# A change to a kernel

A Trainium2 kernel in raw Bass for eight cores. Each change is traced through the code before it is run; then its result is given, and at the end why.

## The inputs

From the reference program:

~~~python
kernel_name = 'mk_seq_postln_d1_jaxref_1024_3ed59e'
def setup_inputs(seed: int = 0):
    np.random.seed(seed)
    _w = jnp.asarray
    def _L0_attn_setup():
        import jax, jax.numpy as jnp
        import numpy as np
        import math
        D_MODEL = 1024
        N_HEADS = 16
        HEAD_DIM = D_MODEL // N_HEADS
        ROT_DIM = min(32, D_MODEL // 4)
        def _xavier(key, fan_in, fan_out):
            lim = math.sqrt(6.0 / (fan_in + fan_out))
            return jax.random.uniform(key, (fan_in, fan_out), jnp.float32, -lim, lim)
        key = jax.random.key(seed)
        ks = jax.random.split(key, 6)
        x = jax.random.normal(ks[0], (2, 2048, D_MODEL), jnp.float32)
        Wq = _xavier(ks[1], D_MODEL, D_MODEL)
        Wk = _xavier(ks[2], D_MODEL, D_MODEL)
        Wv = _xavier(ks[3], D_MODEL, D_MODEL)
        Wr = _xavier(ks[4], D_MODEL, N_HEADS * ROT_DIM)
        Wo = _xavier(ks[5], D_MODEL, D_MODEL)
        z = jnp.zeros((D_MODEL,), jnp.float32)
        zr = jnp.zeros((N_HEADS * ROT_DIM,), jnp.float32)
        return {'x': x, 'Wq': Wq, 'bq': z, 'Wk': Wk, 'bk': z, 'Wv': Wv, 'bv': z, 'Wr': Wr, 'br': zr, 'Wo': Wo, 'bo': z}
    _L0_attn_in = _L0_attn_setup()
    def _L0_ffn_setup():
        import jax, jax.numpy as jnp
        import numpy as np
        B, S, D, O, E, K = (4, 2048, 1024, 1024, 8, 2)
        key = jax.random.key(seed)
        ks = jax.random.split(key, 5)
        scale_in = 1.0 / np.sqrt(D)
        x = jax.random.normal(ks[0], (B, S, D), dtype=jnp.float32)
        gate_w = jax.random.uniform(ks[1], (E, D), jnp.float32, -scale_in, scale_in)
        gate_b = jax.random.uniform(ks[2], (E,), jnp.float32, -scale_in, scale_in)
        expert_w = jax.random.uniform(ks[3], (E, D, O), jnp.float32, -scale_in, scale_in)
        expert_b = jax.random.uniform(ks[4], (E, O), jnp.float32, -scale_in, scale_in)
        return {'x': x, 'gate_w': gate_w, 'gate_b': gate_b, 'expert_w': expert_w, 'expert_b': expert_b}
    _L0_ffn_in = _L0_ffn_setup()
    _d = {
        "L0_attn_x": _L0_attn_in["x"],
        "L0_attn_Wq": _L0_attn_in["Wq"],
        "L0_attn_bq": _L0_attn_in["bq"],
        "L0_attn_Wk": _L0_attn_in["Wk"],
        "L0_attn_bk": _L0_attn_in["bk"],
        "L0_attn_Wv": _L0_attn_in["Wv"],
        "L0_attn_bv": _L0_attn_in["bv"],
        "L0_attn_Wr": _L0_attn_in["Wr"],
        "L0_attn_br": _L0_attn_in["br"],
        "L0_attn_Wo": _L0_attn_in["Wo"],
        "L0_attn_bo": _L0_attn_in["bo"],
        "L0_ffn_gate_w": _L0_ffn_in["gate_w"],
        "L0_ffn_gate_b": _L0_ffn_in["gate_b"],
        "L0_ffn_expert_w": _L0_ffn_in["expert_w"],
        "L0_ffn_expert_b": _L0_ffn_in["expert_b"],
    }
    _x0 = _d["L0_attn_x"]
    _d["L0_attn_x"] = jax.random.normal(jax.random.fold_in(jax.random.key(seed), 1), (4, 4096, 1024), dtype=_x0.dtype)
    del _x0
    return _d
~~~

## The kernel

This version passes the check below. Parts that the changes do not touch are left out, as marked.

~~~python
import math
import numpy as np
from contextlib import ExitStack
import concourse.bass as bass
import concourse.mybir as mybir
from concourse.bass_utils import run_bass_kernel_spmd
F32 = mybir.dt.float32
BF16 = mybir.dt.bfloat16
U32 = mybir.dt.uint32
AF = mybir.ActivationFunctionType
ALU = mybir.AluOpType
AX = mybir.AxisListType
B, S, D = 4, 4096, 1024
H, DH, DR = 16, 64, 32
DC = DH + DR
SCALE = 1.0 / math.sqrt(DC)
E = 8
SQ = S // 2
# ... lines 19 to 21 left out
NTC = SQ // 128
# ... lines 23 to 28 left out
KQV = V1 + VL
NCST = 328
NT = 39
def declare(nc):
# ... lines 33 to 39 left out
    t["out"] = nc.dram_tensor("out", [SQ, D], F32, kind="ExternalOutput")
    t["ks"] = nc.dram_tensor("ks", [D, 2 * S], BF16)
    t["rs"] = nc.dram_tensor("rs", [H * DR, 2 * S], BF16)
    t["qs"] = nc.dram_tensor("qs", [D, 2 * SQ], BF16)
    t["nk"] = nc.dram_tensor("nk", [H, S // 2], BF16)
# ... lines 45 to 51 stand in the diff
    def __init__(self, nc, st):
        self.nc, self.st = nc, st
    def sb(self, name, shape, dt=F32):
        return self.st.enter_context(self.nc.sbuf_tensor(name, shape, dt))
    def ps(self, name, shape):
        return self.st.enter_context(self.nc.psum_tensor(name, shape, F32))
    def sem(self, name):
        return self.st.enter_context(self.nc.semaphore(name))
# ... lines 60 to 63 left out
            "c1024": m.sb("c1024", [128, 1]), "ceps": m.sb("ceps", [128, 1]),
            "czero": m.sb("czero", [128, 1]), "cneg": m.sb("cneg", [128, 1]),
            "cone": m.sb("cone", [128, 1]), "cn30": m.sb("cn30", [128, 1])}
def phase1(nc, t, c, ao, kqv0, s_vst, s_head0):
# ... lines 68 to 71 left out
    with ExitStack() as st:
# ... lines 73 to 105 left out
        s_xh, s_xl = m.sem("s_xh"), m.sem("s_xl")
# ... lines 107 to 126 left out
        def bias(kind, co):
# ... lines 128 to 132 left out
        with nc.Block() as blk:
            @blk.tensor
            def _(e):
# ... lines 136 to 141 left out
                def norms(gt, ic):
                    k = first_ev(gt) + ic
                    kind = chunks(gt)[ic][0]
                    e.wait_ge(s_sq, k + 1)
                    if ic == 0:
                        e.wait_ge(s_em, 3)
                        if gt > 0:
                            e.wait_ge(s_mk, gt)
                    col = ic if kind != "q" else ic - 12
                    em = emat[:, col * 128:col * 128 + 128]
                    sq = sqb[k % 4][:, :]
                    if kind == "k":
                        e.matmul(nk_ps[:, :], em, sq, start=(ic == 0), stop=False).then_inc(s_nk, 1)
                    elif kind == "r":
                        if gt < NQ:
                            if ic == 8 and gt > 0:
                                e.wait_ge(s_nqs, gt)
                            e.matmul(nq_ps[:, :], em, sq, start=(ic == 8), stop=False)
                        e.matmul(nk_ps[:, :], em, sq, start=False, stop=(ic == 11)).then_inc(s_nk, 1)
                    else:
                        mm = e.matmul(nq_ps[:, :], em, sq, start=False, stop=(ic == 19))
                        mm.then_inc(s_nk, 1)
# ... lines 164 to 195 left out
            def _(e):
# ... lines 197 to 214 left out
                for gt in range(NKV):
                    cl = chunks(gt)
                    for (ic, (kind, co)) in enumerate(cl):
# ... lines 218 to 224 left out
                        if kind != "v":
# ... lines 226 to 228 left out
                            e.activation(ev[k % 4][:, 0:512], ps, AF.Identity,
                                         bias=bias(kind, co)).then_inc(s_eh, 1)
                            if k >= 4:
                                e.wait_ge(s_nk, k - 3)
                            e.activation(sqb[k % 4][:, :], ps, AF.Square,
                                         bias=bias(kind, co)).then_inc(s_sq, 1)
# ... lines 235 to 249 left out
            def _(e):
# ... lines 251 to 305 left out
            def _(e):
# ... lines 307 to 380 left out
            def _(e):
# ... lines 382 to 426 left out
def phase2(nc, t, c, ao, kqv0, s_wo, s_a0, s_vst, s_head0):
# ... lines 428 to 432 left out
    with ExitStack() as st:
# ... lines 434 to 441 left out
        rec = m.sb("rec", [128, 8])
# ... lines 443 to 452 left out
        with nc.Block() as blk:
            @blk.sync
            def _(e):
# ... lines 456 to 475 left out
            def _(e):
# ... lines 477 to 534 left out
            def _(e):
# ... lines 536 to 547 left out
                for it in range(NIT):
# ... lines 549 to 553 left out
                    e.activation(p32[it % NP][:, :], sc_ps[it % 2][:, :], AF.Exp,
                                 scale=SCALE).then_inc(s2e, 1)
# ... lines 556 to 563 left out
            def _(e):
                def normalise(bi):
# ... lines 566 to 571 left out
                    t3 = tot[:, :].rearrange("p (q d) -> p q d", q=8, d=DH)
                    e.tensor_add(t3, o3[:, :, 0:DH], o3[:, :, DH + 1:VW]).then_inc(s2nr, 1)
                    e.wait_ge(s2nr, 2 * bi + 2)
                    dst = ao[:, qb * 8 * D:(qb + 1) * 8 * D].rearrange("p (q d) -> p q d", q=8, d=D)
                    r3 = rec[:, :].rearrange("p (q o) -> p q o", q=8, o=1).to_broadcast([128, 8, DH])
                    e.tensor_mul(t3, t3, r3).then_inc(s2nm, 1)
# ... lines 578 to 581 left out
                    e.tensor_add(dst[:, :, hh * DH:hh * DH + DH], t3, b3).then_inc(s2no, 1)
                for it in range(0, NIT, 2):
# ... lines 584 to 595 left out
                    if it == NIT - 12:
                        e.wait_ge(s2ah, 1)
                        e.tensor_sub(a0row[:, D:2 * D], ao[:, 0:D], a0row[:, 0:D]).then_inc(s2al, 1)
# ... lines 599 to 605 stand in the diff
        cst = m.sb("cst_sb", [128, NCST])
        triu = m.sb("triu", [128, 128], BF16)
        wring = m.sb("wring", [128, 4 * 8192], BF16)
        whalf = [kqv0[:, 0:8192], kqv0[:, 8192:16384]] + [wring[:, i * 8192:(i + 1) * 8192] for i in range(4)]
        aT = [kqv0[:, 18432:20480], wring[:, 0:2048], wring[:, 2048:4096]]
# ... lines 611 to 617 left out
        xrow = [m.sb(f"xrow{i}", [128, 2 * D], BF16) for i in range(2)]
        xT2 = kqv0[:, 16384:16384 + 4 * D]
        xT = [xT2[:, i * 2 * D:(i + 1) * 2 * D] for i in range(2)]
        ysb2 = m.sb("ysb", [128, 2 * D])
        ysb = [ysb2[:, i * D:(i + 1) * D] for i in range(2)]
# ... lines 623 to 628 left out
        st6 = [m.sb(f"st6{i}", [128, 16]) for i in range(2)]
# ... lines 630 to 638 left out
        wcmp = ysb2[:, 1280:1280 + 7 * (NT + 1)]
        wexp = m.sb("wexp", [128, NT + 1])
        wsame = m.sb("wsame", [128, NT])
        wrow = m.sb("wrow", [128, NT])
# ... lines 643 to 650 stand in the diff
        tok_i = m.sb("tok_i", [128, NCOL], U32)
# ... lines 652 to 657 stand in the diff
        def inner(x, n, k):
            return x.rearrange("p (t o) -> p t o", t=n, o=1).to_broadcast([128, n, k])
        def outer(x, n, k):
# ... lines 661 to 672 stand in the diff
        s_xq = [m.sem("s_xq0"), m.sem("s_xq1")]
        s_ta = [m.sem(f"s_ta{i}") for i in range(3)]
        s_ht = [m.sem("s_ht0"), m.sem("s_ht1")]
        s_xb, s_ah, s_al, s_y, s_s1 = m.sem("s_xb"), m.sem("s_ah"), m.sem("s_al"), m.sem("s_y"), m.sem("s_s1")
        s_sq, s_ln, s_rc, s_sd, s_h1 = m.sem("s_sq"), m.sem("s_ln"), m.sem("s_rc"), m.sem("s_sd"), m.sem("s_h1")
# ... lines 678 to 706 stand in the diff
                e.dma_start(cst[:, :], t["cst"][:, :]).then_inc(s_cst, 16)
                e.dma_start(gw_f[:, :], t["gw_fm"][:, :]).then_inc(s_cst, 16)
# ... lines 709 to 714 left out
                def turn_attn(tc):
                    e.wait_ge(s_al, tc)
                    if tc >= 3:
                        e.wait_ge(s_y, 2 * tc - 4)
# ... lines 719 to 726 stand in the diff
                                          ).then_inc(s_ht[tc % 2], 16)
                own_rows(0)
# ... lines 729 to 737 left out
                h1_out(NTC - 1)
                e.wait_ge(s_y, 2 * NTC)
# ... lines 740 to 758 stand in the diff
                                         bass.IndirectOffsetOnAxis(ap=widx[:, j:j + 1], axis=0),
                                         bounds_check=wlast, oob_is_err=False
                                         ).then_inc(s_w[2 * b + ot], 16)
                def bias_rows(i):
                    j, b = tile_of(i), buffer_of(i)
                    e.indirect_dma_start(ebt[b][:, :], None, t["eb"][:, :],
                                         bass.IndirectOffsetOnAxis(ap=eidx[:, j:j + 1], axis=0),
                                         bounds_check=elast, oob_is_err=False
# ... lines 767 to 793 stand in the diff
                token_rows(0)
# ... lines 795 to 837 stand in the diff
                    o = ot * 8192 + j * 1024 + hl * 512
                    return kqv0[:, o:o + 512]
# ... lines 840 to 845 left out
                def project(tc):
                    for ot in range(2):
# ... lines 848 to 855 left out
                        split_product(bk[2 + slot % 3][:, :],
                                      lambda j: a[:, j * 128:j * 128 + 128],
                                      lambda j: a[:, D + j * 128:D + j * 128 + 128],
                                      lambda j: wo(ot, 0, j), lambda j: wo(ot, 1, j)).then_inc(s_y, 1)
# ... lines 860 to 878 left out
                e.wait_ge(s_mb, 1)
                e.wait_ge(s_tri, 1)
                e.wait_ge(s_lg, NTC)
# ... lines 882 to 886 left out
                mm.then_inc(s_rk, 1)
                for k in range(32):
                    if k % 16 == 0:
                        e.wait_ge(s_ab, 4 * (k // 16 + 1))
                    mm = e.matmul(bk[6][:, 0:2 * NCOL], amat[:, k, :], bmat[:, k, :],
# ... lines 892 to 899 stand in the diff
                        for j in range(8):
                            o = hl * D + j * 128
                            tp = e.transpose(out[:, j * 128:j * 128 + 128],
                                             xrow[i % 2][:, o:o + 128], c["idb"][:, :])
                        tp.then_inc(sem, 1)
                e.wait_ge(s_tok, 1)
                gather_transposes(0)
                for i in range(NT):
# ... lines 908 to 910 left out
                    for ot in range(2):
# ... lines 912 to 914 left out
                        if ot == 0:
                            e.wait_ge(s_xtl, i + 1)
                            e.wait_ge(s_xth, i + 1)
                        if q >= 4:
                            e.wait_ge(s_ye, q - 3)
                        split_product(bk[q % 4][:, :],
# ... lines 921 to 923 left out
                                      lambda j: w[:, j * 1024 + 512:j * 1024 + 1024]).then_inc(s_ym, 1)
            @blk.scalar
            def _(e):
                def attn_hi(tc):
                    if tc >= 3:
                        e.wait_ge(s_ta[(tc - 2) % 3], a_turned(tc - 2))
                    e.copy(arow[tc % 2][:, 0:D], ao[:, tc * D:(tc + 1) * D]).then_inc(s_ah, 1)
# ... lines 931 to 937 stand in the diff
                e.copy(gw_h[:, :], gw_f[:, :]).then_inc(s_gwh, 1)
                attn_hi(1)
                attn_hi(2)
                for tc in range(NTC):
# ... lines 942 to 946 left out
                    e.activation(sq3, s1b[tc % 2], AF.Square, accum_out=st3[tc % 2][:, 2:3]).then_inc(s_sq, 1)
                    e.wait_ge(s_rc, tc + 1)
                    e.activation(st3[tc % 2][:, 7:8], st3[tc % 2][:, 6:7], AF.Sqrt).then_inc(s_sd, 1)
# ... lines 950 to 980 stand in the diff
                    e.wait_ge(s_ah, tc)
                    e.tensor_sub(arow[tc % 2][:, D:2 * D], ao[:, tc * D:(tc + 1) * D],
                                 arow[tc % 2][:, 0:D]).then_inc(s_al, 1)
                def logits_out(tc):
                    e.wait_ge(s_lgm, tc + 1)
                    e.tensor_add(lg[:, tc * 8:tc * 8 + 8], bk[7][:, 0:8], gb_b[:, :]).then_inc(s_lg, 1)
                def stats(sv, s_step, n):
                    e.tensor_scalar(sv[:, 3:4], sv[:, 0:1], sv[:, 1:2], c["c1024"][:, :], op0=ALU.add,
                                    op1=ALU.mult).then_inc(s_step, 1)
                    e.wait_ge(s_step, n + 1)
                    e.tensor_mul(sv[:, 4:5], sv[:, 3:4], sv[:, 3:4]).then_inc(s_step, 1)
                    e.wait_ge(s_step, n + 2)
                    e.scalar_tensor_tensor(sv[:, 5:6], sv[:, 2:3], c["c1024"][:, :], sv[:, 4:5], op0=ALU.mult,
                                           op1=ALU.subtract).then_inc(s_step, 1)
                    e.wait_ge(s_step, n + 3)
                    e.tensor_add(sv[:, 4:5], sv[:, 5:6], c["ceps"][:, :]).then_inc(s_step, 1)
# ... lines 997 to 1002 left out
                for tc in range(NTC):
                    sv = st3[tc % 2]
                    if tc + 3 < NTC:
                        attn_lo(tc + 3)
                    for ot in range(2):
# ... lines 1008 to 1012 left out
                        e.scalar_tensor_tensor(s1b[tc % 2][:, o], bk[2 + (2 + 2 * tc + ot) % 3][:, :],
                                               c["czero"][:, :], xq[tc % 2][:, o], op0=ALU.add, op1=ALU.add,
                                               accum_out=sv[:, ot:ot + 1]).then_inc(s_s1, 1)
# ... lines 1016 to 1074 left out
                sl3 = t3(slots[:, :])
# ... lines 1076 to 1081 left out
                e.tensor_scalar(colf[:, :], slots[:, :], 1.0 / 128.0, -0.498, op0=ALU.mult,
                                op1=ALU.add).then_inc(s_rt, 1)
                e.wait_ge(s_rt, 23)
                e.tensor_scalar(colf[:, :], colf[:, :], 12582912.0, -12582912.0, op0=ALU.add,
                                op1=ALU.add).then_inc(s_rt, 1)
                e.wait_ge(s_rt, 24)
                e.scalar_tensor_tensor(rowf[:, :], colf[:, :], -128.0, slots[:, :], op0=ALU.mult,
                                       op1=ALU.add).then_inc(s_rt, 1)
                e.wait_ge(s_rt, 25)
                for h in range(2):
                    k = slice(16 * h, 16 * h + 16)
                    b = bmat[:, k, :]
                    e.tensor_tensor(amat[:, k, :], outer(IO, 16, 128), inner(rowf[:, k], 16, 128),
                                    ALU.is_equal).then_inc(s_ab, 1)
                    e.tensor_tensor(b[:, :, 0:NCOL], outer(IO[:, 0:NCOL], 16, NCOL), inner(colf[:, k], 16, NCOL),
                                    ALU.is_equal).then_inc(s_ab, 1)
                    e.wait_ge(s_ab, 4 * h + 2)
                    e.tensor_scalar(b[:, :, NCOL:2 * NCOL], b[:, :, 0:NCOL], PI, None,
                                    op0=ALU.mult).then_inc(s_ab, 1)
                    e.wait_ge(s_ab, 4 * h + 3)
                    e.tensor_tensor(b[:, :, 0:NCOL], b[:, :, 0:NCOL], inner(TCV[:, k], 16, NCOL),
# ... lines 1103 to 1141 stand in the diff
                    if ot == 0:
# ... lines 1143 to 1195 stand in the diff
    with ExitStack() as g:
        c = consts(nc, g)
        with ExitStack() as p:
            m = Mem(nc, p)
            ao = m.sb("ao", [128, NTC * D])
            kqv0 = m.sb("kqv0", [128, KQV], BF16)
# ... lines 1202 to 1206 left out
def constants():
    p = np.arange(128, dtype=np.float32)[:, None]
    own = np.where(np.isin(np.arange(NT), (12, 24)), 0, 4096)
# ... lines 1210 to 1216 stand in the diff
    ws = {k: np.ascontiguousarray(np.asarray(v, dtype=np.float32))
          for (k, v) in inputs.items() if k != "L0_attn_x"}
    ident = np.eye(128, dtype=np.float32)
    b_fm = np.ascontiguousarray(np.concatenate(
# ... lines 1221 to 1226 left out
    for core in range(8):
        b, half = core // 2, core % 2
        own = xs[b, half * SQ:(half + 1) * SQ]
# ... lines 1230 to 1241 left out
    for core in range(8):
# ... lines 1243 to 1245 left out
~~~

## The check

Each version is built for the chip and then run in the instruction-level simulator with its race detector on. The run must end, and the outputs must be finite and agree with the reference within bounds. A version can fail by a data race, a semaphore race, a deadlock, NaN or inf, wrong values, a read of memory that it has not written, or a refusal by the build. The simulator fills memory that was never written with NaN and refuses most reads of bytes that still belong to an earlier tile.

## Change 1, to the kernel above

~~~diff
--- before.py
+++ after.py
@@ -45,7 +45,8 @@
     t["nq"] = nc.dram_tensor("nq", [H, SQ], BF16)
     t["vscr"] = nc.dram_tensor("vscr", [128, H, VL], BF16)
     t["wsp"] = [nc.dram_tensor(f"wsp{i}", [(E + 1) * 128, 8 * D], BF16) for i in range(2)]
-    t["h1s"] = nc.dram_tensor("h1s", [SQ, 2 * D], BF16)
+    t["h1s"] = nc.dram_tensor("h1s", [SQ, D], F32)
+    t["rec"] = nc.dram_tensor("recd", [128 * 33, 4], F32)
     t["ysc"] = nc.dram_tensor("ysc", [NT * 128, D], F32)
     return t
 class Mem:
@@ -599,7 +600,7 @@
                 normalise(H * NB - 1)
 def phase34(nc, t, c, ao, kqv0, s_wo, s_a0):
     START = (0, 12, 24)
-    FIRST = 35 * 128
+    SHIFT = (32, 35)
     NCOL = NT
     with ExitStack() as st:
         m = Mem(nc, st)
@@ -643,8 +644,12 @@
         widx = m.sb("widx", [128, NT], U32)
         eidx = m.sb("eidx", [128, NT], U32)
         slots = m.sb("slots", [128, 32])
-        slot_i = m.sb("slot_i", [128, 32], U32)
-        late_i = m.sb("late_i", [128, 32], U32)
+        recs = m.sb("recs", [128, 33 * 4])
+        rect = m.sb("rect", [128, NT * 4])
+        recu, rectu = recs[:, :].bitcast(U32), rect[:, :].bitcast(U32)
+        ridx = m.sb("ridx", [128, NCOL], U32)
+        ordf = m.sb("ordf", [128, 64])
+        nlate = m.sb("nlate", [128, 48])
         colf = m.sb("colf", [128, 32])
         rowf = m.sb("rowf", [128, 32])
         tokf = m.sb("tokf", [128, NCOL])
@@ -652,6 +657,10 @@
         gts = m.sb("gts", [128, 48])
         amat = xT2.rearrange("p (k r) -> p k r", k=32, r=128)
         bmat = ysb2[:, :].bitcast(BF16)[:, 0:32 * 2 * NCOL].rearrange("p (k r) -> p k r", k=32, r=2 * NCOL)
+        xf = [ao[:, i * D:(i + 1) * D] for i in range(5)]
+        prow = [ao[:, (5 + i) * D:(6 + i) * D] for i in range(2)]
+        zo = [ao[:, (7 + i) * D:(8 + i) * D] for i in range(3)]
+        junk = ao[:, 10 * D:11 * D]
         bk = [m.ps(f"bank{i}", [128, 512]) for i in range(8)]
         def t3(x, n=16):
             return x.rearrange("p (t e) -> p t e", t=n)
@@ -661,12 +670,16 @@
             return x.rearrange("p (o e) -> p o e", o=1, e=k).to_broadcast([128, n, k])
         IO, W8, J128, LT = cst[:, 0:128], cst[:, 128:136], cst[:, 136:152], cst[:, 152:216]
         IOX, OWN, PI, TCV = cst[:, 216:256], cst[:, 256:295], cst[:, 295:296], cst[:, 296:328]
+        order = sorted(range(NT), key=lambda j: 3 * j - SHIFT[0] * (j >= START[1]) - SHIFT[1] * (j >= START[2]))
         def tile_of(i):
-            return START[i % 3] + i // 3 if i < 36 else i
+            return order[i]
         def buffer_of(i):
-            return i % 3 if i < 36 else 2
+            return min(order[i] // 12, 2)
         def turn_of(i):
-            return i // 3 if i < 36 else i - 24
+            return order[i] - START[buffer_of(i)]
+        def follower(i):
+            j = order[i] + 1
+            return None if j >= NT or j in START else order.index(j)
         s_cst, s_tri = m.sem("s_cst"), m.sem("s_tri")
         s_gwh, s_gwl = m.sem("s_gwh"), m.sem("s_gwl")
         s_bo = m.sem("s_bo")
@@ -678,29 +691,32 @@
         s_hi, s_lo = m.sem("s_hi"), m.sem("s_lo")
         s_hd = [m.sem("s_hd0"), m.sem("s_hd1")]
         s_lgm, s_lg = m.sem("s_lgm"), m.sem("s_lg")
-        s_rt, s_mb, s_rk, s_wx, s_sl, s_ab, s_tb, s_tok = (
-            m.sem("s_rt"), m.sem("s_mb"), m.sem("s_rk"), m.sem("s_wx"), m.sem("s_sl"), m.sem("s_ab"),
+        s_rt, s_mb, s_rk, s_wx, s_rec, s_ab, s_tb, s_tok = (
+            m.sem("s_rt"), m.sem("s_mb"), m.sem("s_rk"), m.sem("s_wx"), m.sem("s_rec"), m.sem("s_ab"),
             m.sem("s_tb"), m.sem("s_tok"))
         s_gd, s_gx, s_g = m.sem("s_gd"), m.sem("s_gx"), m.sem("s_g")
-        s_xr = [m.sem(f"s_xr{i}") for i in range(2)]
-        s_pre, s_nm, s_cm = m.sem("s_pre"), m.sem("s_nm"), m.sem("s_cm")
+        s_xr = [m.sem(f"s_xr{i}") for i in range(4)]
+        s_xh, s_xl, s_rd = m.sem("s_xh"), m.sem("s_xl"), m.sem("s_rd")
+        s_pre, s_nm = m.sem("s_pre"), m.sem("s_nm")
         s_w = [m.sem(f"s_w{i}") for i in range(6)]
         s_eb = [m.sem(f"s_eb{i}") for i in range(3)]
         s_xp, s_lq, s_xth, s_xtl = m.sem("s_xp"), m.sem("s_lq"), m.sem("s_xth"), m.sem("s_xtl")
         s_ym, s_ye = m.sem("s_ym"), m.sem("s_ye")
         s_yd = [m.sem(f"s_yd{i}") for i in range(2)]
-        s_yg = [m.sem(f"s_yg{i}") for i in range(12)]
+        s_rg = [m.sem("s_rg0"), m.sem("s_rg1")]
+        s_pg = [m.sem("s_pg0"), m.sem("s_pg1")]
+        s_od = [m.sem(f"s_od{i}") for i in range(3)]
         s_ca, s_cb, s_cq, s_cl, s_cr, s_cs, s_co = (
             m.sem("s_ca"), m.sem("s_cb"), m.sem("s_cq"), m.sem("s_cl"), m.sem("s_cr"), m.sem("s_cs"),
             m.sem("s_co"))
-        s_cd = [m.sem(f"s_cd{i}") for i in range(12)]
-        y1 = [kqv0[:, i * 2048:(i + 1) * 2048].bitcast(F32) for i in range(8)] + [
-            wring[:, i * 2048:(i + 1) * 2048].bitcast(F32) for i in range(8, 12)]
-        y2 = [wring[:, i * 2048:(i + 1) * 2048].bitcast(F32) for i in list(range(8)) + list(range(12, 16))]
         def a_turned(tc):
             return 16 * (tc // 3 + (tc % 3 > 0))
         def y_landed(n):
             return 16 * (n // 2 + 1)
+        def pair_landed(n):
+            return 16 * ((n + 1) // 2)
+        def out_landed(n):
+            return 16 * ((n + 2) // 3)
         with nc.Block() as blk:
             @blk.sync
             def _(e):
@@ -719,8 +735,10 @@
                     e.dma_start_transpose(aT[tc % 3].rearrange("p (j t) -> p j t", j=16, t=128), arow[tc % 2]
                                           ).then_inc(s_ta[tc % 3], 16)
                 def h1_out(tc):
+                    e.wait_ge(s_h1, tc + 1)
+                    e.dma_start(t["h1s"][tc * 128:(tc + 1) * 128, :], ao[:, tc * D:(tc + 1) * D]
+                                ).then_inc(s_hd[tc % 2], 16)
                     e.wait_ge(s_lo, tc + 1)
-                    e.dma_start(t["h1s"][tc * 128:(tc + 1) * 128, :], xrow[tc % 2][:, :]).then_inc(s_hd[tc % 2], 16)
                     if tc >= 2:
                         e.wait_ge(s_lgm, tc - 1)
                     e.dma_start_transpose(hT[tc % 2].rearrange("p (j t) -> p j t", j=16, t=128), xrow[tc % 2][:, :]
@@ -740,19 +758,16 @@
                 for ot in range(2):
                     e.dma_start(whalf[ot], t["wsp"][ot][0:128, :]).then_inc(s_pre, 16)
                 e.dma_start(ebt[0][:, :], t["eb"][0:1, :].to_broadcast([128, D])).then_inc(s_pre, 16)
+                e.wait_ge(s_rec, 10)
+                e.dma_start(t["rec"].rearrange("(p v) c -> p (v c)", p=128, v=33), recs[:, :]).then_inc(s_rd, 16)
                 for i in range(NT):
                     j = tile_of(i)
                     e.wait_ge(s_ye, 2 * i + 2)
                     e.dma_start(t["ysc"][j * 128:(j + 1) * 128, :], ysb[i % 2]).then_inc(s_yd[i % 2], 16)
-                for tc in range(NTC):
-                    e.wait_ge(s_co, tc + 1)
-                    e.dma_start(t["out"][tc * 128:(tc + 1) * 128, :], y1[tc % 12]).then_inc(s_cd[tc % 12], 16)
-                for i in range(12):
-                    e.wait_ge(s_cd[i], 32 if i < NTC - 12 else 16)
             @blk.gpsimd
             def _(e):
                 wlast, elast = e.to_reg(E * 128 - 1), e.to_reg(E - 1)
-                early, ylast = e.to_reg(FIRST - 1), e.to_reg(NT * 128 - 1)
+                ylast, olast = e.to_reg(NT * 128 - 1), e.to_reg(SQ - 1)
                 def weight_half(i, ot):
                     j, b = tile_of(i), buffer_of(i)
                     e.indirect_dma_start(whalf[2 * b + ot], None, t["wsp"][ot][:, :],
@@ -767,27 +782,42 @@
                                          ).then_inc(s_eb[b], 16)
                 def token_rows(n):
                     j = tile_of(n)
-                    e.indirect_dma_start(xrow[n % 2][:, :], None, t["h1s"][:, :],
+                    if n >= 4:
+                        e.wait_ge(s_xl, n - 3)
+                    if n >= 6:
+                        e.wait_ge(s_ca, n - 5)
+                    e.indirect_dma_start(xf[n % 5], None, t["h1s"][:, :],
                                          bass.IndirectOffsetOnAxis(ap=tok_i[:, j:j + 1], axis=0)
-                                         ).then_inc(s_xr[n % 2], 16)
+                                         ).then_inc(s_xr[n % 4], 16)
+                def record_rows(n):
+                    j = tile_of(n)
+                    e.indirect_dma_start(rect[:, 4 * n:4 * n + 4], None, t["rec"][:, :],
+                                         bass.IndirectOffsetOnAxis(ap=ridx[:, j:j + 1], axis=0)
+                                         ).then_inc(s_rg[n % 2], 16)
+                def other_rows(n):
+                    e.wait_ge(s_rg[n % 2], pair_landed(n))
+                    e.wait_ge(s_yd[(n - 1) % 2], y_landed(n - 1))
+                    if n >= 2:
+                        e.wait_ge(s_yd[n % 2], y_landed(n - 2))
+                    if n >= 3:
+                        e.wait_ge(s_cb, 2 * (n - 2))
+                    e.indirect_dma_start(prow[n % 2], None, t["ysc"][:, :],
+                                         bass.IndirectOffsetOnAxis(ap=rectu[:, 4 * n:4 * n + 1], axis=0),
+                                         bounds_check=ylast, oob_is_err=False).then_inc(s_pg[n % 2], 16)
+                def out_rows(n):
+                    e.wait_ge(s_co, n)
+                    if n >= 2:
+                        e.wait_ge(s_od[(n - 1) % 3], out_landed(n - 1))
+                    e.indirect_dma_start(t["out"][:, :],
+                                         bass.IndirectOffsetOnAxis(ap=rectu[:, 4 * n + 1:4 * n + 2], axis=0),
+                                         zo[n % 3], None, bounds_check=olast, oob_is_err=False
+                                         ).then_inc(s_od[n % 3], 16)
                 e.wait_ge(s_cst, 48)
                 e.tensor_scalar(triu[:, :], IO, PI, None, op0=ALU.is_gt).then_inc(s_tri, 1)
                 e.wait_ge(s_bo, 16)
                 for tc in range(NTC):
                     e.wait_ge(s_xq[tc % 2], 16 * (tc // 2 + 1))
                     e.tensor_add(xq[tc % 2], xq[tc % 2], bo_b).then_inc(s_xb, 1)
-                def choice_rows(tc, idx, last, rows):
-                    for (k, dst) in ((0, y1), (1, y2)):
-                        e.indirect_dma_start(dst[tc % 12], None, t["ysc"][0:rows, :],
-                                             bass.IndirectOffsetOnAxis(
-                                                 ap=idx[:, 2 * tc + k:2 * tc + k + 1], axis=0),
-                                             bounds_check=last, oob_is_err=False).then_inc(s_yg[tc % 12], 16)
-                def next_weights(i):
-                    for ot in range(2):
-                        e.wait_ge(s_ym, 2 * i - 5 + ot)
-                        weight_half(i, ot)
-                    e.wait_ge(s_ye, 2 * i - 4)
-                    bias_rows(i)
                 e.wait_ge(s_hd[0], 16 * (NTC // 2))
                 e.wait_ge(s_hd[1], 16 * (NTC // 2))
                 e.wait_ge(s_tok, 1)
@@ -795,43 +825,34 @@
                 token_rows(1)
                 e.wait_ge(s_wx, 2)
                 e.wait_ge(s_pre, 48)
-                for i in range(3):
-                    if i == 2:
-                        e.wait_ge(s_lq, 1)
+                for i in (0, 2, 3):
+                    if i == 3:
                         token_rows(2)
                     weight_half(i, 0)
                     weight_half(i, 1)
                     bias_rows(i)
-                for i in range(NT - 3):
-                    e.wait_ge(s_lq, i + 2)
-                    token_rows(i + 3)
-                    if i < 33:
-                        next_weights(i + 3)
-                e.wait_ge(s_sl, 2)
-                e.wait_ge(s_yd[0], y_landed(34))
-                e.wait_ge(s_yd[1], y_landed(33))
-                tc = 0
-                for i in (36, 37, 38):
-                    e.wait_ge(s_ym, 2 * i - 1)
-                    weight_half(i, 0)
-                    for _ in range(2 + i % 2):
-                        choice_rows(tc, slot_i, early, FIRST)
-                        tc += 1
-                    e.wait_ge(s_ym, 2 * i)
-                    weight_half(i, 1)
-                    e.wait_ge(s_ye, 2 * i)
-                    bias_rows(i)
-                choice_rows(tc, slot_i, early, FIRST)
-                for n in range(NT - 2, NT):
-                    e.wait_ge(s_yd[n % 2], y_landed(n))
-                for tc in range(8):
-                    e.wait_ge(s_yg[tc], 32)
-                    choice_rows(tc, late_i, ylast, NT * 128)
-                for tc in range(8, NTC):
-                    if tc >= 12:
-                        e.wait_ge(s_cd[tc % 12], 16)
-                        e.wait_ge(s_cb, 2 * (tc - 11))
-                    choice_rows(tc, slot_i, ylast, NT * 128)
+                e.wait_ge(s_tok, 2)
+                e.wait_ge(s_rd, 16)
+                for i in range(NT):
+                    if i + 3 < NT:
+                        token_rows(i + 3)
+                    if i + 1 < NT:
+                        record_rows(i + 1)
+                    if follower(i) is not None:
+                        e.wait_ge(s_ym, 2 * i + 1)
+                        weight_half(follower(i), 0)
+                    if i >= 1:
+                        other_rows(i)
+                    if follower(i) is not None:
+                        e.wait_ge(s_ym, 2 * i + 2)
+                        weight_half(follower(i), 1)
+                        e.wait_ge(s_ye, 2 * i + 2)
+                        bias_rows(follower(i))
+                    if i >= 2:
+                        out_rows(i - 1)
+                out_rows(NT - 1)
+                for n in (NT - 3, NT - 2, NT - 1):
+                    e.wait_ge(s_od[n % 3], out_landed(n))
             @blk.tensor
             def _(e):
                 def wo(ot, hl, j):
@@ -892,8 +913,8 @@
                                   start=(k == 0), stop=(k == 31))
                 mm.then_inc(s_tb, 1)
                 def gather_transposes(i):
-                    e.wait_ge(s_xr[i % 2], 16 * (i // 2 + 1))
-                    for (hl, sem, done) in ((0, s_xp, s_xth), (1, s_lq, s_xtl)):
+                    for (hl, have, sem, done) in ((0, s_xh, s_xp, s_xth), (1, s_xl, s_lq, s_xtl)):
+                        e.wait_ge(have, i + 1)
                         if i >= 2:
                             e.wait_ge(done, i - 1)
                         out = bk[4 + 2 * hl + i % 2][:, :].bitcast(BF16)
@@ -931,7 +952,6 @@
                 def h1_hi(tc):
                     e.wait_ge(s_h1, tc + 1)
                     if tc >= 2:
-                        e.wait_ge(s_hd[tc % 2], 16 * (tc // 2))
                         e.wait_ge(s_ht[tc % 2], 16 * (tc // 2))
                     e.copy(xrow[tc % 2][:, 0:D], ao[:, tc * D:(tc + 1) * D]).then_inc(s_hi, 1)
                 e.wait_ge(s_cst, 48)
@@ -950,31 +970,38 @@
                     h1_hi(tc)
                 e.wait_ge(s_gd, 1)
                 e.activation(ex[:, 0:16], mx[:, 48:64], AF.Exp).then_inc(s_gx, 1)
-                for i in range(NT):
+                def x_hi(i):
+                    e.wait_ge(s_xr[i % 4], 16 * (i // 4 + 1))
+                    if i >= 2:
+                        e.wait_ge(s_xp, i - 1)
+                    e.copy(xrow[i % 2][:, 0:D], xf[i % 5]).then_inc(s_xh, 1)
+                def x_turned(i):
                     e.wait_ge(s_xp, i + 1)
                     if i >= 2:
                         e.wait_ge(s_ym, 2 * i - 2)
                     e.copy(xT[i % 2][:, 0:D], bk[4 + i % 2][:, :].bitcast(BF16)).then_inc(s_xth, 1)
-                def norms(pr):
-                    sv = st6[pr % 2]
-                    e.wait_ge(s_nm, pr + 1)
-                    for k in range(2):
-                        y = y1[(2 * pr + k) % 12]
-                        e.activation(y, y, AF.Identity, scale=sv[:, 12 + k:13 + k], bias=sv[:, 10 + k:11 + k]
-                                     ).then_inc(s_co, 1)
-                for pr in range(NTC // 2):
-                    sv = st6[pr % 2]
-                    for k in range(2):
-                        tc = 2 * pr + k
-                        e.wait_ge(s_cb, 2 * tc + 2)
-                        if tc >= 1:
-                            e.wait_ge(s_cq, tc)
-                        e.activation(ysb[0], y1[tc % 12], AF.Square, accum_out=sv[:, 4 + k:5 + k]).then_inc(s_cq, 1)
-                    if pr >= 1:
-                        norms(pr - 1)
-                    e.wait_ge(s_cr, pr + 1)
-                    e.activation(sv[:, 14:16], sv[:, 10:12], AF.Sqrt, bias=c["ceps"][:, :]).then_inc(s_cs, 1)
-                norms(NTC // 2 - 1)
+                    e.wait_ge(s_lq, i + 1)
+                    e.copy(xT[i % 2][:, D:2 * D], bk[6 + i % 2][:, :].bitcast(BF16)).then_inc(s_xtl, 1)
+                def finish(n):
+                    sv, z = st6[n % 2], zo[n % 3]
+                    e.wait_ge(s_cb, 2 * n)
+                    if n >= 2:
+                        e.wait_ge(s_cq, n - 1)
+                    e.activation(junk, z, AF.Square, accum_out=sv[:, 2:3]).then_inc(s_cq, 1)
+                    e.wait_ge(s_cr, n)
+                    e.activation(sv[:, 7:8], sv[:, 5:6], AF.Sqrt, bias=c["ceps"][:, :]).then_inc(s_cs, 1)
+                    e.wait_ge(s_nm, n)
+                    e.activation(z, z, AF.Identity, scale=sv[:, 8:9], bias=sv[:, 9:10]).then_inc(s_co, 1)
+                x_hi(0)
+                x_hi(1)
+                x_turned(0)
+                for i in range(NT + 1):
+                    if i + 1 < NT:
+                        x_turned(i + 1)
+                    if i + 2 < NT:
+                        x_hi(i + 2)
+                    if i >= 2:
+                        finish(i - 1)
             @blk.vector
             def _(e):
                 def attn_lo(tc):
@@ -1103,39 +1130,73 @@
                                     ALU.mult).then_inc(s_ab, 1)
                 e.wait_ge(s_tb, 1)
                 e.tensor_copy(tokf[:, :], bk[6][:, NCOL:2 * NCOL]).then_inc(s_rt, 1)
-                e.wait_ge(s_rt, 26)
-                e.scalar_tensor_tensor(tok_i[:, :], bk[6][:, 0:NCOL], 128.0, tokf[:, :], op0=ALU.mult,
+                e.tensor_scalar(wsame[:, :], bk[6][:, 0:NCOL], 0.49, -0.49, op0=ALU.mult,
+                                op1=ALU.add).then_inc(s_rt, 1)
+                e.wait_ge(s_rt, 27)
+                e.tensor_scalar(wsame[:, :], wsame[:, :], 12582912.0, -12582912.0, op0=ALU.add,
+                                op1=ALU.add).then_inc(s_rt, 1)
+                e.wait_ge(s_rt, 28)
+                e.scalar_tensor_tensor(tok_i[:, :], wsame[:, :], 128.0, tokf[:, :], op0=ALU.mult,
+                                       op1=ALU.add).then_inc(s_tok, 1)
+                e.scalar_tensor_tensor(ridx[:, :], tokf[:, :], 33.0, bk[6][:, 0:NCOL], op0=ALU.mult,
                                        op1=ALU.add).then_inc(s_tok, 1)
                 e.tensor_tensor(t3(wcmp, NT + 1), outer(end[:, 0:7], NT + 1, 7), inner(IOX, NT + 1, 7),
                                 ALU.is_le).then_inc(s_rt, 1)
-                e.wait_ge(s_rt, 27)
+                e.wait_ge(s_rt, 29)
                 e.tensor_reduce(wexp[:, :], t3(wcmp, NT + 1), AX.X, ALU.add).then_inc(s_rt, 1)
-                e.wait_ge(s_rt, 28)
+                e.wait_ge(s_rt, 30)
+                e.wait_ge(s_tok, 1)
                 cur, prev = wexp[:, 1:NT + 1], wexp[:, 0:NT]
                 e.tensor_tensor(wsame[:, :], cur, prev, ALU.is_equal).then_inc(s_rt, 1)
                 e.tensor_scalar(wrow[:, :], cur, 128.0, PI, op0=ALU.mult, op1=ALU.add).then_inc(s_rt, 1)
-                e.wait_ge(s_rt, 30)
+                e.wait_ge(s_rt, 32)
                 e.tensor_mul(wsame[:, :], wsame[:, :], OWN).then_inc(s_rt, 1)
-                e.wait_ge(s_rt, 31)
+                e.wait_ge(s_rt, 33)
                 e.tensor_add(widx[:, :], wrow[:, :], wsame[:, :]).then_inc(s_wx, 1)
                 e.tensor_add(eidx[:, :], cur, wsame[:, :]).then_inc(s_wx, 1)
-                e.tensor_copy(slot_i[:, :], slots[:, :]).then_inc(s_sl, 1)
-                e.tensor_scalar(rowf[:, :], slots[:, :], float(FIRST), 8192.0, op0=ALU.is_lt,
-                                op1=ALU.mult).then_inc(s_rt, 1)
-                e.wait_ge(s_rt, 32)
-                e.tensor_add(late_i[:, :], slots[:, :], rowf[:, :]).then_inc(s_sl, 1)
+                def x_lo(i):
+                    e.wait_ge(s_xr[i % 4], 16 * (i // 4 + 1))
+                    e.wait_ge(s_xh, i + 1)
+                    if i >= 2:
+                        e.wait_ge(s_lq, i - 1)
+                    e.tensor_sub(xrow[i % 2][:, D:2 * D], xf[i % 5], xrow[i % 2][:, 0:D]).then_inc(s_xl, 1)
                 g1, g2, den = gts[:, 0:16], gts[:, 16:32], mx[:, 32:48]
                 e.wait_ge(s_gx, 1)
                 e.tensor_scalar(den, ex[:, 0:16], 1.0, None, op0=ALU.add).then_inc(s_rt, 1)
-                e.wait_ge(s_rt, 33)
+                e.wait_ge(s_rt, 34)
                 e.reciprocal(g1, den).then_inc(s_rt, 1)
-                e.wait_ge(s_rt, 34)
+                e.wait_ge(s_rt, 35)
                 e.tensor_mul(g2, g1, ex[:, 0:16]).then_inc(s_g, 1)
-                def x_lo(i):
-                    e.wait_ge(s_lq, i + 1)
-                    if i >= 2:
-                        e.wait_ge(s_ym, 2 * i - 2)
-                    e.tensor_copy(xT[i % 2][:, D:2 * D], bk[6 + i % 2][:, :].bitcast(BF16)).then_inc(s_xtl, 1)
+                x_lo(0)
+                x_lo(1)
+                late = 8192.0
+                e.tensor_scalar(ordf[:, 0:32], colf[:, :], float(START[1]), float(SHIFT[0]), op0=ALU.is_ge,
+                                op1=ALU.mult).then_inc(s_rt, 1)
+                e.tensor_scalar(ordf[:, 32:64], colf[:, :], float(START[2]), float(SHIFT[1]), op0=ALU.is_ge,
+                                op1=ALU.mult).then_inc(s_rt, 1)
+                e.tensor_scalar(nlate[:, 32:48], J128, PI, None, op0=ALU.add).then_inc(s_rt, 1)
+                e.tensor_scalar(recu[:, 0:2], IO[:, 0:2], 0.0, late, op0=ALU.mult, op1=ALU.add).then_inc(s_rec, 1)
+                e.tensor_scalar(recs[:, 2:4], IO[:, 0:2], 0.0, None, op0=ALU.mult).then_inc(s_rec, 1)
+                e.wait_ge(s_rt, 37)
+                e.scalar_tensor_tensor(ordf[:, 0:32], colf[:, :], 3.0, ordf[:, 0:32], op0=ALU.mult,
+                                       op1=ALU.subtract).then_inc(s_rt, 1)
+                e.wait_ge(s_rt, 39)
+                e.tensor_sub(ordf[:, 0:32], ordf[:, 0:32], ordf[:, 32:64]).then_inc(s_rt, 1)
+                e.wait_ge(s_rt, 40)
+                at = t3(ordf[:, 0:32])
+                e.tensor_tensor(t3(nlate[:, 0:16]), at[:, :, 0:1], at[:, :, 1:2], ALU.is_lt).then_inc(s_rt, 1)
+                e.tensor_tensor(t3(nlate[:, 16:32]), at[:, :, 0:1], at[:, :, 1:2], ALU.is_gt).then_inc(s_rt, 1)
+                e.wait_ge(s_rt, 42)
+                e.wait_ge(s_g, 1)
+                ru, rf = t3(recu[:, 4:132]), t3(recs[:, 4:132])
+                for k in range(2):
+                    n, o = t3(nlate[:, 16 * k:16 * k + 16]), 4 * k
+                    e.scalar_tensor_tensor(ru[:, :, o:o + 1], n, late, sl3[:, :, 1 - k:2 - k], op0=ALU.mult,
+                                           op1=ALU.add).then_inc(s_rec, 1)
+                    e.scalar_tensor_tensor(ru[:, :, o + 1:o + 2], n, late, t3(nlate[:, 32:48]), op0=ALU.mult,
+                                           op1=ALU.add).then_inc(s_rec, 1)
+                    e.tensor_copy(rf[:, :, o + 2:o + 3], t3((g1, g2)[k])).then_inc(s_rec, 1)
+                    e.tensor_copy(rf[:, :, o + 3:o + 4], t3((g2, g1)[k])).then_inc(s_rec, 1)
                 def y_out(i, ot):
                     q, o, b = 2 * i + ot, slice(ot * 512, ot * 512 + 512), buffer_of(i)
                     e.wait_ge(s_ym, q + 1)
@@ -1143,53 +1204,53 @@
                         e.wait_ge(s_eb[b], 16 * (turn_of(i) + 1))
                         if i >= 2:
                             e.wait_ge(s_yd[i % 2], y_landed(i - 2))
+                        if i >= 3:
+                            e.wait_ge(s_ca, i - 2)
                     e.tensor_add(ysb[i % 2][:, o], bk[q % 4][:, :], ebt[b][:, o]).then_inc(s_ye, 1)
-                x_lo(0)
-                for i in range(NT):
-                    if i + 1 < NT:
-                        x_lo(i + 1)
-                    y_out(i, 0)
-                    y_out(i, 1)
-                def combine(tc):
-                    sv, k, p = st6[tc // 2 % 2], tc % 2, tc % 12
-                    e.wait_ge(s_yg[p], 64 if tc < 8 else 32 if tc < 12 else 96)
-                    e.scalar_tensor_tensor(y1[p], y1[p], g1[:, tc:tc + 1], ao[:, tc * D:(tc + 1) * D],
+                def combine(n):
+                    sv, z = st6[n % 2], zo[n % 3]
+                    e.wait_ge(s_ye, 2 * n + 2)
+                    e.wait_ge(s_rg[n % 2], pair_landed(n))
+                    if n >= 4:
+                        e.wait_ge(s_od[n % 3], out_landed(n - 3))
+                    e.scalar_tensor_tensor(z, ysb[n % 2], rect[:, 4 * n + 2:4 * n + 3], xf[n % 5],
                                            op0=ALU.mult, op1=ALU.add).then_inc(s_ca, 1)
-                    e.wait_ge(s_ca, tc + 1)
+                    e.wait_ge(s_pg[n % 2], pair_landed(n))
+                    e.wait_ge(s_ca, n)
+                    if n >= 3:
+                        e.wait_ge(s_co, n - 2)
                     for ot in range(2):
                         o = slice(ot * 512, ot * 512 + 512)
-                        e.scalar_tensor_tensor(y1[p][:, o], y2[p][:, o], g2[:, tc:tc + 1], y1[p][:, o],
+                        e.scalar_tensor_tensor(z[:, o], prow[n % 2][:, o], rect[:, 4 * n + 3:4 * n + 4], z[:, o],
                                                op0=ALU.mult, op1=ALU.add,
-                                               accum_out=sv[:, 2 * ot + k:2 * ot + k + 1]).then_inc(s_cb, 1)
-                def spread(pr):
-                    sv = st6[pr % 2]
-                    e.wait_ge(s_cs, pr + 1)
-                    e.reciprocal(sv[:, 12:14], sv[:, 14:16]).then_inc(s_cl, 1)
-                    e.wait_ge(s_cl, 3 * pr + 3)
-                    e.scalar_tensor_tensor(sv[:, 10:12], sv[:, 6:8], c["cneg"][:, :], sv[:, 12:14], op0=ALU.mult,
+                                               accum_out=sv[:, ot:ot + 1]).then_inc(s_cb, 1)
+                    e.wait_ge(s_cb, 2 * n)
+                    e.tensor_scalar(sv[:, 3:4], sv[:, 0:1], sv[:, 1:2], c["c1024"][:, :], op0=ALU.add,
+                                    op1=ALU.mult).then_inc(s_cl, 1)
+                    e.wait_ge(s_cl, 3 * n - 2)
+                    e.tensor_mul(sv[:, 4:5], sv[:, 3:4], sv[:, 3:4]).then_inc(s_cl, 1)
+                    e.wait_ge(s_cl, 3 * n - 1)
+                    e.wait_ge(s_cq, n)
+                    e.scalar_tensor_tensor(sv[:, 5:6], sv[:, 2:3], c["c1024"][:, :], sv[:, 4:5], op0=ALU.mult,
+                                           op1=ALU.subtract).then_inc(s_cr, 1)
+                def spread(n):
+                    sv = st6[n % 2]
+                    e.wait_ge(s_cs, n)
+                    e.reciprocal(sv[:, 8:9], sv[:, 7:8]).then_inc(s_cl, 1)
+                    e.wait_ge(s_cl, 3 * n)
+                    e.scalar_tensor_tensor(sv[:, 9:10], sv[:, 3:4], c["cneg"][:, :], sv[:, 8:9], op0=ALU.mult,
                                            op1=ALU.mult).then_inc(s_nm, 1)
-                e.wait_ge(s_g, 1)
-                combine(0)
-                combine(1)
-                for pr in range(NTC // 2):
-                    sv = st6[pr % 2]
-                    if pr >= 1:
-                        spread(pr - 1)
-                    if 2 * pr + 2 < NTC:
-                        combine(2 * pr + 2)
-                        combine(2 * pr + 3)
-                    e.wait_ge(s_cb, 4 * pr + 4)
-                    e.scalar_tensor_tensor(sv[:, 6:8], sv[:, 0:2], c["cone"][:, :], sv[:, 2:4], op0=ALU.mult,
-                                           op1=ALU.add).then_inc(s_cl, 1)
-                    e.wait_ge(s_cl, 3 * pr + 1)
-                    e.tensor_scalar(sv[:, 6:8], sv[:, 6:8], 1.0 / 1024.0, None, op0=ALU.mult).then_inc(s_cm, 1)
-                    e.wait_ge(s_cm, pr + 1)
-                    e.tensor_mul(sv[:, 8:10], sv[:, 6:8], sv[:, 6:8]).then_inc(s_cl, 1)
-                    e.wait_ge(s_cl, 3 * pr + 2)
-                    e.wait_ge(s_cq, 2 * pr + 2)
-                    e.scalar_tensor_tensor(sv[:, 10:12], sv[:, 4:6], c["c1024"][:, :], sv[:, 8:10], op0=ALU.mult,
-                                           op1=ALU.subtract).then_inc(s_cr, 1)
-                spread(NTC // 2 - 1)
+                for i in range(NT + 1):
+                    if i + 2 < NT:
+                        x_lo(i + 2)
+                    if i < NT:
+                        y_out(i, 0)
+                    if i >= 2:
+                        combine(i - 1)
+                    if i < NT:
+                        y_out(i, 1)
+                    if i >= 2:
+                        spread(i - 1)
 def build():
     nc = bass.Bass("TRN2", target_bir_lowering=False)
     t = declare(nc)
@@ -1210,7 +1271,7 @@
     rows = [np.arange(128), 8 - np.arange(8), 128 * np.arange(16),
             np.tril(np.ones((8, 8)), -1).reshape(-1), np.arange(-1, NT), own]
     left = np.concatenate([np.broadcast_to(r, (128, len(r))) for r in rows], axis=1)
-    tcv = np.broadcast_to(np.repeat(np.arange(16), 2), (128, 32))
+    tcv = np.broadcast_to(np.arange(1, 33), (128, 32))
     return np.ascontiguousarray(np.concatenate([left, p, tcv], axis=1).astype(np.float32))
 def kernel(**inputs):
     xs = np.ascontiguousarray(np.asarray(inputs["L0_attn_x"], dtype=np.float32))
~~~

### Trace

1. The diff, in order.
 - `declare`: `h1s` becomes [SQ, D] F32; `recd` [4224, 4] F32 is new.
 - `SHIFT`, `order`, `tile_of`, `buffer_of`, `turn_of`, `follower`: a new tile order.
 - SBUF: `recs`, `rect`, `ridx`, `ordf`, `nlate` added; `slot_i`, `late_i` removed. `xf`, `prow`, `zo`, `junk` are views of `ao`; `y1`, `y2` are gone.
 - Semaphores: `s_xr` x4, `s_xh`, `s_xl`, `s_rd`, `s_rg`, `s_pg`, `s_od`, `s_rec` added; `s_sl`, `s_yg`, `s_cd`, `s_cm` removed.
 - Sync: `h1_out` stores `ao`, `recs` is stored, and the output loop is removed.
 - GpSimd: token, record, pair and output rows are interleaved with weights.
 - Tensor: transposes wait on `s_xh`/`s_xl`, banks 4 to 7.
 - Scalar and vector: hi/lo split, per-tile combine and norm.
 - `tcv` becomes 1..32.

2. Tile order. Keys are 3j for j<12, 4,7,..,37 for 12..23, and 5,8,..,47 for 24..38. All are distinct. The order begins 0, 1, 12, 24, 2, 13, 25, 3 and ends 11, 22, 34, 23, 35, 36, 37, 38. Initial weights `for i in (0, 2, 3)` are tiles 0, 12, 24, one per buffer. `follower(0)` is 1, `follower(2)` is tile 13 at i=5, and `follower(38)` is None. Each buffer sees its tiles in ascending j, so `turn_of` counts match. Weight half 0 is overwritten after `s_ym` 2i+1, half 1 after 2i+2, and bias after `s_ye` 2i+2: each after its last reader.

3. Token index. For slot k the matmul value is k+1, or 0 for an empty row. `wsame` is round(0.49k): k=1 gives 0, k=2 gives 1 (0.98), k=30 gives 15 (14.7), k=31 gives 15 (15.19), and empty gives 0. So `tok_i` lies in 0..2047, which matters because that gather passes no `bounds_check`. Values up to 32 and 127 are exact in bf16.

4. Records. `ridx` = 33p + k + 1, and empty rows read record 0. `recs` column 0:4 holds 8192, 8192, 0, 0; columns 4:132 are written by eight instructions with o=0 and o=4. `s_rec` reaches 2+8=10, matching `wait_ge(s_rec, 10)`. For k=0, `is_lt` marks the case where choice 0's tile comes first; adding 8192 passes both 4991 and 2047, so pair and output are skipped there. For k=1, `is_gt` does the same. Gates are (g1,g2) and (g2,g1). Every token is written once, at its later tile. Tile 0 can never be the later one, so starting combine at n=1 loses nothing.

5. Could a skipped pair row supply NaN? `prow` starts as old `ao` content, which is finite h1. Default rows use gate 0 times a finite number, and early rows give a finite result that is not stored. This closes.

6. `s_rt` by hand: tokf 26, wsame 27, 28, wcmp 29, wexp 30, wsame/wrow 31-32, OWN product 33, den 34, g1 35, ordf 36-37, nlate 38, then 39, 40, 41, 42. Each wait names the count of its last producer. `wait_ge(s_tok, 1)` protects `wsame` from being rewritten before `tok_i` has read it.

7. Does PE write bank 6 while `ridx` reads it? `gather_transposes(0)` hl=1 first waits `s_xl` 1, from `x_lo(0)`, which follows `ridx` on the vector queue. The Trainium skill, under PSUM, calls the vector queue strict FIFO. Closed.

8. `ao` reuse. `token_rows(0)` waits both `s_hd` at 128, so all `h1s` stores have read `ao` and landed. The last vector and scalar readers precede `s_tok`. `h1_hi` loses its `s_hd` wait because that DMA no longer reads `xrow`; `s_ht` still guards it.

9. `xf` has five slots. `token_rows(5)` overwrites slot 0 after `s_xl`>=2, and tile 0 has no combine. `token_rows(6)` waits `s_ca` 1, combine(1), the reader of slot 1. The last, n=38, waits `s_ca` 33: same slot. `s_xr[n%4]` is reused only after `x_lo(n-4)`, which waited for its full count.

10. `xrow` high half. `x_hi(i)` waits only `s_xp` i-1, yet `x_lo(i-2)` also reads those bytes. Is that a race? Before `x_hi(i)` the scalar engine runs `x_turned(i-1)`, which waits `s_lq` i. That needs the low transposes of tile i-1, hence `x_lo(i-1)`, hence `x_lo(i-2)`. Closed.

11. `rect`, `prow`, `zo`. `pair_landed` gives 16, 16, 32, 32 for n=1..4, two alternating semaphores. `record_rows(n+2)` follows `other_rows(n)`, which waited for record n. `prow[n%2]` is rewritten after `s_cb` 2(n-2). `out_landed` gives 16, 16, 16, 32; combine(4) waits `s_od[1]` at 16, output 1. For `st6`, combine(n) waits `s_co` n-2. `s_cl` runs 3n-2, 3n-1, 3n. `junk` is ordered by `s_cq`.

12. `ysb`. `y_out(i,0)` waits the store of i-2 and `s_ca` i-2, the combine that read it. combine(n) runs in vector trip n+1, before `y_out(n+2,0)`.

13. `ysc`. `other_rows(n)` waits for stores n-1 and n-2; older ones are implied. A store cannot overlap an earlier store on the same `s_yd`, because `y_out` waited. Store n, after `s_ye` 2n+2, is not ordered against gather n, whose source is `t["ysc"][:, :]`. Are bytes shared? Valid indices point only at tiles earlier in the order; rows of tile n are never named, and others exceed the bound. The actual bytes are disjoint. A detector that took the whole declared source as read would report a race here; nothing printed settles that.

14. Deadlock, middle trip i=10. Vector: `x_lo(12)` needs token 12 (GpSimd trip 9, start) and `x_hi(12)` (scalar trip 10, before `finish(9)`). `y_out(10,0)` needs PE tile 10, whose x was turned in scalar trip 9. combine(9) needs `other_rows(9)` in GpSimd trip 9, which waits `s_ym` 19 and store 8. `s_od` for combine(9) is output 6, issued in GpSimd trip 7 after `finish(6)`. `y_out(10,1)` releases GpSimd's `s_ye` 22. No cycle. First trip: `x_hi(0)`, `x_hi(1)`, `x_turned(0)` run before the loop and `x_lo(0)`, `x_lo(1)` before the records, so `gather_transposes(1)` can proceed. Last trip 39 runs combine(38), `spread(38)`, `finish(38)`, then `out_rows(38)` and its final waits. PE's middle lines are left out.

15. Operands: the indirect scatter has its offset on `out`, index tiles are U32, and DMAs touch SBUF and DRAM only. SBUF growth is about 1.5 KiB; the total cannot be formed.

16. Weighing: indices, counts and slot reuse all close. The riskiest access is the `ysc` gather beside store n; the `s_yd` waits and the index rule keep its real bytes apart. A pass is forecast, with a data race as the main alternative.

Verdict before the run: it passes the check (chance of passing: 66 in 100).

### Result

The version failed with a semaphore race.

~~~text
SemaphoreRace: The program ends on core 0 but no engine of the core is ordered after these semaphore increments. Wait for each on core 0 before the program ends (a plain Pool drain also waits for Pool's own DMAs):
  semaphore $225 s_yd0: SP (I-41630) (incremented it to 320)
~~~

## Trying a fix

The message names `s_yd0`, which SP raised to 320 with nothing on core 0 ordered after it. The `ysc` store of trip i adds 16 to `s_yd[i % 2]`; the even trips 0 to 38 are 20 stores, so 320 is the store of trip 38. Vector's last wait on that semaphore, in `y_out(38, 0)`, and GpSimd's, in `other_rows(38)`, both ask for `y_landed(36)`, which is 304. The change removed the GpSimd loop over `range(NT - 2, NT)`, which had waited for the last two stores. `s_yd1` ends at 304 and `other_rows(38)` still waits for that. A repair can wait for 320 before the program ends. SP, right after its store loop, is the place that delays no other work; the final `s_od`, `s_pg` and `s_rg` counts already have waits.

~~~diff
--- before.py
+++ after.py
@@ -765,4 +765,5 @@
                     e.wait_ge(s_ye, 2 * i + 2)
                     e.dma_start(t["ysc"][j * 128:(j + 1) * 128, :], ysb[i % 2]).then_inc(s_yd[i % 2], 16)
+                e.wait_ge(s_yd[(NT - 1) % 2], y_landed(NT - 1))
             @blk.gpsimd
             def _(e):
~~~

With NT = 39 the new wait asks `s_yd[0]` for 16 * (38 // 2 + 1) = 320, exactly the reported count. It is SP's last instruction in the block and waits only for a DMA already issued, so it can add no cycle and takes no memory. The risk is a fault behind this one: wrong values from the new order or records, or a race between the `ysc` gather and the current store. The reported failure was an end-of-program one, which favours a pass. Chance of passing: 82 in 100.

The patched version passed the check.

The run confirms that the wait for 320 clears the message, and that no second fault stood behind it in the simulator; the patched version was not run on a chip. The patch cures the fault and keeps the whole change. It gives up only that SP's block may end while the last `ysc` store is in flight. The passing run reports no other semaphore whose last increment is left without order; some of the waits, such as those on `s_w`, stand in left-out lines.

## Why change 1 failed

The deciding rule comes from the message: some engine of the core must be ordered after every DMA's increment before the program ends. Before the change, the deleted line `e.wait_ge(s_yd[n % 2], y_landed(n))`, over the last two stores, supplied that order.

Tile 38 is last in the order, so it is never a token's earlier choice and nothing reads its rows. The unread rows cannot spoil `out`. The Trainium skill's DMA page wants a DMA's semaphore at 0 at first use; whether a store still in flight at the end does harm on a chip is unclear.

The trace in hindsight. Step 1 listed the removed semaphores and the removed output loop, but not the deleted `s_yd` waits over `range(NT - 2, NT)`. No step then visited the program's end for `s_yd`. Step 12 paired `ysb` reuse with the store of i-2, and step 13 took stores n-1 and n-2 as waited for. Both hold, but at n=38 they stop at store 37. Step 14 mentioned `out_rows(38)` "and its final waits" without listing which semaphores those waits cover. Comparing the final count of `s_yd0` with the largest wait on it would have shown the gap. Step 16's "counts" that "all close" is therefore false for `s_yd0`, and it named the wrong access as the riskiest.

Step 13 left open whether the detector would report a race between store n and the gather over `t["ysc"][:, :]`. The patched version keeps both lines as they were and passed, so it reports none there. That agrees with the step's claim that the real bytes are disjoint.

To carry over. When a change deletes a block of waits or the readers of a DMA's result, compare each DMA semaphore's final count with the largest wait left on it, last trip included. A final store that nothing reads has no natural waiter. For Pool's own DMAs the message also accepts a plain Pool drain; this store was issued by SP.
